# A change to a kernel

A Trainium2 kernel in raw Bass. Each change is traced through the code before it is run; then its result is given, and at the end why.

## The inputs

From the reference program:

~~~python
kernel_name = 'mk_gnn_preln_d4_gnn_r32_91e867'
~~~

The reference program's inputs, by name, type and shape:

~~~text
x: float32 [3125, 96]
src: int32 [100000]
dst: int32 [100000]
edge_attr_32: float32 [100000, 32]
edge_attr_96: float32 [100000, 96]
L1_gnn_W1: float32 [96, 96]
L1_gnn_b1: float32 [96]
L1_gnn_W2: float32 [96, 96]
L1_gnn_b2: float32 [96]
L1_gnn_W3: float32 [96, 96]
L1_gnn_b3: float32 [96]
L2_gnn_W1: float32 [96, 96]
L2_gnn_b1: float32 [96]
L2_gnn_W2: float32 [96, 96]
L2_gnn_b2: float32 [96]
L3_gnn_mW1: float32 [128, 96]
L3_gnn_mb1: float32 [96]
L3_gnn_mW2: float32 [96, 96]
L3_gnn_mb2: float32 [96]
L3_gnn_gW1: float32 [128, 96]
L3_gnn_gb1: float32 [96]
L3_gnn_gW2: float32 [96, 1]
L3_gnn_gb2: float32 [1]
L3_gnn_uW1: float32 [192, 96]
L3_gnn_ub1: float32 [96]
L3_gnn_uW2: float32 [96, 96]
L3_gnn_ub2: float32 [96]
L3_gnn_ln_g: float32 [96]
L3_gnn_ln_b: float32 [96]
~~~

## The kernel

This version passes the check below. Parts that the changes do not touch are left out, as marked.

~~~python
import concourse.bass as bass
from concourse import mybir
from contextlib import ExitStack
N = 3125
D = 96
DE = 32
E = 100000
NP = 125
NT = N // NP
EP = 128
GT = 8
NG = 98
ET = NG * GT
SUB = 4
NPAIR = ET // 2
CW = N + 3
BANK = 512
HOPS = 10
ALPHA = 0.1
BETA = 0.9
THETA = BETA ** HOPS + ALPHA * sum(BETA ** i for i in range(HOPS))
LIFT = 64.0
EPS = 1e-5
LOADS = 25
FAR = 8192.0
SPAN = 64
RING = 7
LAG = 2
KEPT = 6
SLOTS = 3
STEPS = 8191
WIN = 20
NW = -(-N // WIN)
WB = 4
WG = 12
ROUND = 12582912.0
WROW = 28
PAIRS = 65535
GROUPS = [(m, min(4, NT - m)) for m in range(0, NT, 4)]
CHUNKS = [(0, 8), (8, 16), (16, 22), (22, 25)]
F32 = mybir.dt.float32
F16 = mybir.dt.float16
BF16 = mybir.dt.bfloat16
I32 = mybir.dt.int32
ALU = mybir.AluOpType
ACT = mybir.ActivationFunctionType
AX = mybir.AxisListType.X
def spread(ap, n):
    return ap.unsqueeze(2).to_broadcast([ap.shape[0], ap.shape[1], n])
def within(nc, value, most):
    return nc.s_assert_within(value, 0, most, skip_runtime_bounds_check_because=
                              "the tables that the bounds are read from hold it in this range for any edges")
class Chain:
    def __init__(self, engine, sem):
        self.engine, self.sem, self.count = engine, sem, 0
    def __call__(self, instruction):
        self.count += 1
        instruction.then_inc(self.sem, 1)
        self.engine.wait_ge(self.sem, self.count)
def inverse_root(nc, link, act_in, act_out, dve, value, root, inv, tmp, nth):
    dve.sem_inc(act_in, 1)
    dve.wait_ge(act_out, nth)
    link(nc.vector.reciprocal(inv, root))
    link(nc.vector.tensor_tensor(tmp, inv, inv, ALU.mult))
    link(nc.vector.tensor_tensor(tmp, tmp, value, ALU.mult))
    link(nc.vector.tensor_scalar(tmp, tmp, -0.5, 1.5, ALU.mult, ALU.add))
    link(nc.vector.tensor_tensor(inv, inv, tmp, ALU.mult))
def normalize_relu(nc, link, act_in, act_out, dve, x, h, square, s, nth, relu=True):
    mean, var, root, inv, tmp = (s[:, i, :] for i in range(5))
    link(nc.vector.reduce_sum(mean, x, AX))
    link(nc.vector.tensor_scalar(mean, mean, 1.0 / D, None, ALU.mult))
    link(nc.vector.tensor_tensor(h, x, spread(mean, D), ALU.subtract))
    link(nc.vector.tensor_tensor(square, h, h, ALU.mult))
    link(nc.vector.reduce_sum(var, square, AX))
    link(nc.vector.tensor_scalar(var, var, 1.0 / D, EPS, ALU.mult, ALU.add))
    inverse_root(nc, link, act_in, act_out, dve, var, root, inv, tmp, nth)
    if relu:
        link(nc.vector.scalar_tensor_tensor(out=h, in0=h, scalar=0.0, in1=spread(inv, D),
                                            op0=ALU.max, op1=ALU.mult))
    else:
        link(nc.vector.tensor_tensor(h, h, spread(inv, D), ALU.mult))
class Memory:
    def __init__(self, nc, ctx, stage):
        self.nc, self.ctx, self.stage = nc, ctx, stage
    def sb(self, name, shape, dt):
        return self.ctx.enter_context(self.nc.sbuf_tensor(f"{self.stage}_{name}", shape, dt))
    def ps(self, name, shape, dt):
        return self.ctx.enter_context(self.nc.psum_tensor(f"{self.stage}_{name}", shape, dt))
    def sem(self, name):
        return self.ctx.enter_context(self.nc.semaphore(f"{self.stage}_{name}"))
def count_edges(nc, g, x, src, dst, dst_groups):
    with ExitStack() as ctx:
        m = Memory(nc, ctx, "cnt")
        work = g["work"]
        hot = [m.sb(f"hot{i}", [EP, 2 * BANK], F16) for i in range(2)]
        near = m.sb("near", [EP, 2 * BANK], F16)
        iota = work[:, 5 * BANK:5 * BANK + WIN * NT]
        pairs2 = work[:, 6 * BANK:6 * BANK + 256].rearrange("p (c i) -> p c i", i=2)
# ... lines 99 to 105 stand in the diff
        dst_i = low[:, 6000:6000 + ET].bitcast(I32)
        src_i = low[:, 6800:6800 + ET].bitcast(I32)
        src_f = low[:, 7600:7600 + ET]
        high = low[:, 8400:8400 + ET]
        starts = low[:, 9200:9200 + NW + 1]
        starts_far = low[:, 9400:9400 + NW + 1]
        groups_i = low[:NG, 0:1024].bitcast(I32)
        groups_f = low[:NG, 1024:2048]
        tmin = low[:NG, 2048:2048 + GT]
        tmax = low[:NG, 2064:2064 + GT]
        tile_no = low[:NG, 2110:2110 + GT]
        before = low[:, 2600:2728]
        lowest = low[:NG, 2560:2561]
        highest = low[:NG, 2561:2562]
        strides = low[:NG, 2562:2563]
        first = low[:NG, 2800:2800 + NW]
        last = low[:NG, 3000:3000 + NW]
        lo_part = low[:NG, 3200:3200 + NW]
        hi_part = low[:NG, 3400:3400 + NW]
        span = low[:, 3600:3606].rearrange("p (a c) -> p a c", a=2)
        in_lo = low[:NG, 10000:10000 + GT * NW].rearrange("p (j c) -> p j c", c=GT)
        in_hi = low[:NG, 12000:12000 + GT * NW].rearrange("p (j c) -> p j c", c=GT)
        tables_ps = m.ps("tables_ps", [128, 3, BANK], F32)
        sums = m.ps("sums", [128, WB, BANK], F32)
        table_ps = tables_ps[:, 0, :]
        wins_ps = tables_ps[:, 1, :]
        steps_ps = tables_ps[:, 2, :]
        loaded = m.sem("loaded"); made = m.sem("made"); chain = m.sem("chain")
        root_asked = m.sem("root_asked"); root_done = m.sem("root_done")
# ... lines 135 to 141 stand in the diff
        block = ctx.enter_context(nc.Block())
        def slot_parts(of, at):
            slot = within(nc, of.snap(at), BANK)
            return slot, [hot[i][:, bass.ds(slot, WIN * NT)] for i in range(2)], near[:, bass.ds(slot, 256)]
        def windows(of, i, n=WG, lows=False):
            row = wins[0:1, bass.ds(i * WROW, n + 1 + n if lows else n + 1)]
            _, got = nc.values_load_multi_w_load_instructions(
                row, engines=[of], min_val=0, max_val=NW * NPAIR,
                skip_runtime_bounds_check_because="the table is made on the chip from the numbers of pairs")
            return [v & PAIRS for v in got[0:n + 1]], got[n + 1:]
        @block.sync
        def _(sp):
            sp.dma_start(groups_i, dst_groups).then_inc(loaded, 16)
            sp.dma_start(src_i, src).then_inc(loaded, 16)
            sp.dma_start(dst_i, dst).then_inc(loaded, 16)
            sp.dma_start(g["x"][:, :, :], x.rearrange("(t p) d -> p t d", p=NP)).then_inc(loaded, 16)
        @block.gpsimd
        def _(pool):
            nc.gpsimd.iota(first, [[WIN, NW]], base=0, channel_multiplier=0,
                           allow_small_or_imprecise_dtypes=True).then_inc(made, 1)
            nc.gpsimd.iota(last, [[WIN, NW]], base=WIN - 1, channel_multiplier=0,
                           allow_small_or_imprecise_dtypes=True).then_inc(made, 1)
            nc.gpsimd.iota(tile_no, [[1, GT]], base=0, channel_multiplier=GT,
                           allow_small_or_imprecise_dtypes=True).then_inc(made, 1)
            nc.gpsimd.memset(ident[:, :], 0.0).then_inc(placed, 1)
            nc.gpsimd.memset(before, 1.0).then_inc(placed, 1)
            nc.gpsimd.memset(starts, 1.0).then_inc(placed, 1)
            nc.gpsimd.memset(starts_far, 1.0).then_inc(placed, 1)
            nc.gpsimd.memset(zeros, 0.0).then_inc(made, 1)
            pool.wait_ge(placed, 4)
            nc.gpsimd.affine_select(out=ident[:, :], in_=ident[:, :], compare_op=ALU.not_equal, fill=1.0,
                                    base=0, pattern=[[-1, 128]], channel_multiplier=1).then_inc(made, 1)
            nc.gpsimd.affine_select(out=before, in_=before, compare_op=ALU.is_gt, fill=0.0,
                                    base=0, pattern=[[1, 128]], channel_multiplier=-1).then_inc(made, 1)
            nc.gpsimd.affine_select(out=starts, in_=starts, compare_op=ALU.is_gt, fill=0.0,
# ... lines 177 to 183 stand in the diff
            nc.gpsimd.iota(pairs2, [[1, 128], [0, 2]], base=0, channel_multiplier=0,
# ... lines 185 to 200 stand in the diff
                empty(w, j % WB, min(WIN, N - w * WIN), bounds[j + 1])
            act.wait_ge(root_asked, 1)
            nc.scalar.activation(g["s"][:, 2, :], g["s"][:, 1, :], ACT.Sqrt).then_inc(root_done, 1)
        @block.vector
        def _(dve):
            link = Chain(dve, chain)
            dve.wait_ge(loaded, 64)
            dve.wait_ge(made, 11)
            link(nc.vector.tensor_copy(groups_f, groups_i))
            by_tile = groups_f.rearrange("p (c e) -> p c e", c=GT)
            link(nc.vector.tensor_reduce(tmin, by_tile, AX, ALU.min))
            link(nc.vector.tensor_reduce(tmax, by_tile, AX, ALU.max))
            wide = [NG, NW, GT]
            mins = tmin.unsqueeze(1).to_broadcast(wide)
            maxs = tmax.unsqueeze(1).to_broadcast(wide)
            link(nc.vector.tensor_tensor(in_lo, mins, spread(last, GT), ALU.is_le))
            link(nc.vector.tensor_tensor(in_hi, maxs, spread(first, GT), ALU.is_ge))
            link(nc.vector.tensor_tensor(in_lo, in_lo, in_hi, ALU.mult))
            link(nc.vector.tensor_copy(in_hi, in_lo))
            link(nc.vector.tensor_scalar(tile_no, tile_no, 1.0, None, ALU.add))
            numbers = tile_no.unsqueeze(1).to_broadcast(wide)
            link(nc.vector.tensor_tensor(in_hi, in_hi, numbers, ALU.mult))
            link(nc.vector.tensor_scalar(tile_no, tile_no, -(FAR + 1.0), None, ALU.add))
            link(nc.vector.tensor_tensor(in_lo, in_lo, numbers, ALU.mult))
            link(nc.vector.tensor_reduce(lo_part, in_lo, AX, ALU.min))
            nc.vector.tensor_reduce(hi_part, in_hi, AX, ALU.max).then_inc(parts, 1)
            link(nc.vector.tensor_reduce(lowest, tmin, AX, ALU.min))
            link(nc.vector.tensor_reduce(highest, tmax, AX, ALU.max))
            link(nc.vector.tensor_tensor(strides, highest, lowest, ALU.subtract))
            link(nc.vector.tensor_scalar(strides, strides, 1.0 / SPAN, 0.5 / SPAN - 0.5, ALU.mult, ALU.add))
            link(nc.vector.tensor_scalar(strides, strides, ROUND, -ROUND, ALU.add, ALU.add))
            link(nc.vector.tensor_scalar(strides, strides, 1.0, None, ALU.add))
            link(nc.vector.tensor_copy(src_f, src_i))
            link(nc.vector.tensor_scalar(high, src_f, 1.0 / NP, -(NP // 2) / NP, ALU.mult, ALU.add))
            link(nc.vector.tensor_scalar(high, high, ROUND, -ROUND, ALU.add, ALU.add))
            link(nc.vector.scalar_tensor_tensor(out=src_n[:, 0:ET], in0=high, scalar=-float(NP), in1=src_f,
                                                op0=ALU.mult, op1=ALU.add))
            codes = key[:, 0:ET]
            link(nc.vector.tensor_copy(codes, dst_i))
            link(nc.vector.scalar_tensor_tensor(out=codes, in0=codes, scalar=float(NT), in1=high,
                                                op0=ALU.mult, op1=ALU.add))
            link(nc.vector.memset(key[:, ET:ET + 2], -FAR))
            link(nc.vector.memset(src_n[:, ET:ET + 2], 0.0))
            link(nc.vector.memset(ones[:, :], 1.0))
            dve.wait_ge(turned, 1)
            for a, (w0, n) in enumerate(part_w):
                row = span[0:n, a, :]
                link(nc.vector.tensor_reduce(row[:, 0:1], wins_ps[0:n, 256 * a:256 * a + NG], AX, ALU.min))
                link(nc.vector.tensor_reduce(row[:, 1:2], wins_ps[0:n, 256 * a + 128:256 * a + 128 + NG], AX, ALU.max))
                link(nc.vector.tensor_scalar(row[:, 1:2], row[:, 1:2], 1.0, None, ALU.max))
                link(nc.vector.tensor_scalar(row[:, 0:1], row[:, 0:1], FAR, None, ALU.add))
                link(nc.vector.tensor_scalar(row[:, 2:3], row[:, 1:2], -1.0, None, ALU.add))
                link(nc.vector.tensor_tensor(row[:, 0:1], row[:, 0:1], row[:, 2:3], ALU.min))
                link(nc.vector.tensor_tensor(row[:, 1:2], row[:, 1:2], row[:, 0:1], ALU.subtract))
                link(nc.vector.tensor_scalar(row[:, 1:2], row[:, 1:2], 0.5, 0.25, ALU.mult, ALU.add))
                link(nc.vector.tensor_scalar(row[:, 1:2], row[:, 1:2], ROUND, -ROUND, ALU.add, ALU.add))
            dve.sem_inc(spans, 1)
            dve.wait_ge(rows, 1)
            table = wins[:, :].rearrange("a (w k) -> a w k", k=WROW)
            whole, left = NW // WG, NW % WG
            got = wins_ps[0:1, 0:NW + 1]
            low_of = wins_ps[0:1, 160:160 + NW]
            for k in range(WG + 1):
                nc.vector.tensor_copy(table[:, 0:whole, k:k + 1],
                                      got[:, k:k + 1 + WG * (whole - 1)][:, ::WG].unsqueeze(2))
            nc.vector.tensor_copy(table[:, 0:whole, WG + 1:2 * WG + 1],
                                  low_of[:, 0:WG * whole].rearrange("a (w k) -> a w k", k=WG))
            nc.vector.tensor_copy(table[:, whole, 0:left + 1], got[:, WG * whole:NW + 1])
            link(nc.vector.tensor_copy(table[:, whole, left + 1:2 * left + 1], low_of[:, WG * whole:NW]))
            steps = g["steps"][:, :].rearrange("a (n k) -> a n k", k=4)
            bounds = steps_ps[0:1, 0:NG + 1].unsqueeze(2)
            nc.vector.tensor_copy(steps[:, :, 0:1], bounds[:, 0:NG, :])
            nc.vector.tensor_copy(steps[:, :, 1:2], bounds[:, 1:NG + 1, :])
# ... lines 274 to 308 stand in the diff
            link(nc.vector.tensor_copy(g["indeg"][:, :], table_ps[0:NP, 0:NT]))
        @block.tensor
        def _(pe):
            pe.sem_inc(used, 2)
            for b in range(WB):
                pe.sem_inc(emptied[b], 1)
            pe.wait_ge(made, 11)
            pe.wait_ge(parts, 1)
            for a, (w0, n) in enumerate(part_w):
                nc.tensor.transpose(wins_ps[0:n, 256 * a:256 * a + NG], lo_part[:, w0:w0 + n], ident[0:NG, 0:NG])
                end = nc.tensor.transpose(wins_ps[0:n, 256 * a + 128:256 * a + 128 + NG], hi_part[:, w0:w0 + n],
                                          ident[0:NG, 0:NG])
            end.then_inc(turned, 1)
            pe.wait_ge(spans, 1)
            def row(to, column, matrix, start=True, stop=True):
                return nc.tensor.matmul(to, column, matrix, start=start, stop=stop)
            far = part_w[1][1]
            row(wins_ps[0:1, 0:NW + 1], span[:, 0, 1:2], starts, stop=False)
            row(wins_ps[0:1, 0:NW + 1], span[0:far, 1, 1:2], starts_far[0:far, :], start=False)
            row(wins_ps[0:1, 160:288], span[:, 0, 0:1], ident[:, :])
            row(wins_ps[0:1, 288:288 + far], span[0:far, 1, 0:1], ident[0:far, 0:far])
            row(steps_ps[0:1, 0:NG + 1], strides, before[0:NG, 0:NG + 1])
            row(steps_ps[0:1, 128:128 + NG], lowest, ident[0:NG, 0:NG]).then_inc(rows, 1)
            pe.wait_ge(tables, 1)
            at, upto, turn = (pe.alloc_register(k) for k in ("at", "upto", "turn"))
            pe.reg_mov(at, 0)
            pe.reg_mov(turn, 1)
            def gather(nth, b, begin, end):
                pe.reg_mov(upto, end)
                pe.wait_ge(emptied[b], nth)
                nc.tensor.matmul(sums[:, b, 0:WIN * NT], zeros[:, 0:128], zeros[:, 0:WIN * NT],
                                 start=True, stop=True)
                with pe.Fori(begin, upto):
                    slot, hots, nears = slot_parts(pe, at)
                    for i in range(2):
                        pe.wait_ge(ready[i], turn)
                        end_of_pair = nc.tensor.matmul(
                            sums[:, b, 0:WIN * NT], nears.rearrange("p (c i) -> p i c", i=2)[:, i, :], hots[i],
                            start=False, stop=True, skip_group_check=True)
                    end_of_pair.then_inc(used, 1)
                    pe.reg_add(turn, turn, 1)
                    pe.reg_mov(at, slot * -1 + BANK)
            with pe.Fori(0, NW // WG) as i:
                bounds, _ = windows(mybir.EngineType.PE, i)
                for j in range(WG):
                    gather(i * (WG // WB) + (j // WB + 1), j % WB, bounds[j], bounds[j + 1])
            bounds, _ = windows(mybir.EngineType.PE, NW // WG, NW % WG)
            for j in range(NW % WG):
                gather(NW // WG * (WG // WB) + (j // WB + 1), j % WB, bounds[j], bounds[j + 1])
            for b in range(WB):
                pe.wait_ge(emptied[b], NW // WG * (WG // WB) + 1 + (NW % WG + WB - 1 - b) // WB)
            for m0 in range(NT):
                for k in range(NT):
                    at = k * CW + m0 * NP
                    end = nc.tensor.matmul(table_ps[:, m0:m0 + 1], g["counts"][0:NP, at:at + 128], ones[:, :],
                                           start=(k == 0), stop=(k == NT - 1))
            end.then_inc(degrees, 1)
def power_iterations(nc, g):
    with ExitStack() as ctx:
        m = Memory(nc, ctx, "hop")
        counts, x, h, t, s, indeg = (g[k] for k in ("counts", "x", "h", "t", "s", "indeg"))
        half = [g["work"][0:NP, NT * 2 * D * i:NT * 2 * D * (i + 1)].rearrange("p (t d) -> p t d", t=NT)
                for i in range(2)]
        ones = m.sb("ones", [NP, 1], F16)
        outdeg = m.sb("outdeg", [NP, NT], F32)
        degin = m.sb("degin", [NP, NT], F32)
        rc = m.sb("rc", [NP, NT], F32)
        gain = m.sb("gain", [NP, NT], F32)
        sums = m.ps("sums", [128, 8, BANK], F32)
        set_up = m.sem("set_up"); chain = m.sem("chain"); degrees = m.sem("degrees")
        root_asked = m.sem("root_asked"); root_done = m.sem("root_done")
        value = m.sem("value"); high = m.sem("high"); split = m.sem("split"); scaled = m.sem("scaled")
        summed = m.sem("summed"); drained = m.sem("drained")
        block = ctx.enter_context(nc.Block())
        ngr = len(GROUPS)
        @block.scalar
        def _(act):
            def square_root(nth):
                act.wait_ge(root_asked, nth)
                nc.scalar.activation(s[:, 2, :], s[:, 1, :], ACT.Sqrt).then_inc(root_done, 1)
# ... lines 389 to 401 left out
        def _(dve):
# ... lines 403 to 414 left out
            for q, (m0, n) in enumerate(GROUPS):
                dve.wait_ge(high, q + 1)
                nc.vector.tensor_tensor(half[0][:, m0:m0 + n, D:2 * D], t[:, m0:m0 + n, :],
                                        half[0][:, m0:m0 + n, 0:D], ALU.subtract).then_inc(split, 1)
# ... lines 419 to 425 left out
            dve.sem_inc(drained, 2)
            dve.wait_ge(drained, 2)
            def hop(done, to):
                for q, (m0, n) in enumerate(GROUPS):
# ... lines 430 to 439 left out
                    nc.vector.tensor_tensor(half[to][:, m0:m0 + n, D:2 * D], v, half[to][:, m0:m0 + n, 0:D],
                                            ALU.subtract).then_inc(split, 1)
# ... lines 442 to 450 left out
        def _(pe):
# ... lines 452 to 457 left out
            def hop(done, frm):
                for q, (m0, n) in enumerate(GROUPS):
                    g0 = 4 * ((q + frm) % 2)
                    pe.wait_ge(drained, done + (q + 1))
                    for i in range(n):
                        for k in range(NT):
                            if q == 0 and i == 0 and k % 4 == 0:
                                pe.wait_ge(split, done + (k // 4 + 1))
                            at = k * CW + (m0 + i) * NP
                            last = nc.tensor.matmul(sums[:, g0 + i, 0:2 * D], counts[0:NP, at:at + 128],
# ... lines 468 to 472 left out
def transpose_counts(nc, g, stage):
    with ExitStack() as ctx:
# ... lines 475 to 484 left out
        def _(dve):
            nc.vector.tensor_copy(ident[:, :], g["ident"][0:NP, 0:NP]).then_inc(made, 1)
            for c, (a, b, n) in enumerate(chunks):
                dve.wait_ge(full, c + 1)
                got = near[0:NP, c % 4, 0:512].rearrange("p (n w) -> p n w", w=128)[:, 0:n, 0:NP]
                if a is None:
# ... lines 491 to 496 left out
        def _(act):
            for c, (a, b, n) in enumerate(chunks):
                if a is not None:
# ... lines 500 to 504 left out
        def _(pe):
            pe.wait_ge(made, 1)
            for c, (a, b, n) in enumerate(chunks):
                if c >= 4:
                    pe.wait_ge(near_out, c - 3)
                    pe.wait_ge(far_out, c - 3 if chunks[c - 4][0] is not None else far_chunks)
                if a is not None:
                    far_chunks = c + 1
                for i in range(n):
                    at = 128 * i
                    if a is None:
                        last = nc.tensor.transpose(near[0:NP, c % 4, at:at + NP],
                                                   counts[:, b + i, (b + i) * NP:(b + i + 1) * NP], ident[:, :])
                    else:
                        nc.tensor.transpose(near[0:NP, c % 4, at:at + NP],
                                            counts[:, a, (b + i) * NP:(b + i + 1) * NP], ident[:, :])
                        last = nc.tensor.transpose(far[0:NP, c % 4, at:at + NP],
                                                   counts[:, b + i, a * NP:(a + 1) * NP], ident[:, :])
                last.then_inc(full, 1)
def convolutions(nc, g, weights, biases):
    with ExitStack() as ctx:
        m = Memory(nc, ctx, "conv")
        counts, x, h, t, s, indeg = (g[k] for k in ("counts", "x", "h", "t", "s", "indeg"))
        parts = g["work"][0:NP, 0:NT * 3 * D].bitcast(BF16).rearrange("p (t d) -> p t d", t=NT)
        hT = g["work"][0:D, NT * 3 * D:NT * 3 * D + 2000].bitcast(F32).rearrange("p (i w) -> p i w", i=2)
# ... lines 530 to 566 left out
        def _(dve):
# ... lines 568 to 572 left out
            for c in range(3):
                for q, (m0, n) in enumerate(GROUPS):
# ... lines 575 to 580 left out
                    nc.vector.tensor_tensor(h[:, m0:m0 + n, :], t[:, m0:m0 + n, :], parts[:, m0:m0 + n, 0:D],
                                            ALU.subtract).then_inc(rest, 1)
                    dve.wait_ge(second, k + 1)
                    nc.vector.tensor_tensor(parts[:, m0:m0 + n, 2 * D:3 * D], h[:, m0:m0 + n, :],
                                            parts[:, m0:m0 + n, D:2 * D], ALU.subtract).then_inc(split, 1)
# ... lines 586 to 600 left out
        def _(pe):
            pe.wait_ge(loaded, 96)
            for c in range(3):
# ... lines 604 to 628 left out
                for q, (m0, n) in enumerate(GROUPS):
# ... lines 630 to 634 left out
                    for i in range(n):
                        for j in range(NT):
                            if q == 0 and i == 0 and j % 4 == 0:
                                pe.wait_ge(split, c * ngr + j // 4 + 1)
                            at = j * CW + (m0 + i) * NP
                            last = nc.tensor.matmul(sums[:, 4 * (q % 2) + i, 0:3 * D], counts[0:NP, at:at + 128],
                                                    parts[:, j, :], start=(j == 0), stop=(j == NT - 1))
                    last.then_inc(summed, 1)
def group_steps(nc, g, of, group):
    _, (begin, end, base) = nc.values_load_multi_w_load_instructions(
        g["steps"][0:1, group * 4:group * 4 + 3], engines=[of], min_val=0, max_val=NG * (N // SPAN + 1),
        skip_runtime_bounds_check_because="the table is made on the chip from node numbers up to N")
    return begin & STEPS, end & STEPS, base
def message_layer(nc, g, src, dst, edges, w1, b1, w2, b2):
    with ExitStack() as ctx:
# ... lines 650 to 652 left out
        src_i = m.sb("src_i", [EP, ET], I32)
        dst_i = m.sb("dst_i", [EP, ET], I32)
        dst_f = m.sb("dst_f", [EP, ET], F32)
        iota = m.sb("iota", [EP, N + SPAN], F32)
# ... lines 657 to 692 left out
        def _(pool):
            nc.gpsimd.iota(iota[:, :], [[1, N + SPAN]], base=0, channel_multiplier=0,
# ... lines 695 to 698 left out
            for group in range(NG):
                r = group % RING
                pool.wait_ge(group_done, group + 1)
                for k in range(GT):
                    at = group * GT + k
                    nc.gpsimd.indirect_dma_start(
                        out=rows[:, r, k, :], out_offset=None, in_=table,
                        in_offset=bass.IndirectOffsetOnAxis(ap=src_i[:, at:at + 1], axis=0),
                    ).then_inc(rows_ready[r], 16)
        @block.scalar
        def _(act):
# ... lines 710 to 719 left out
            for q, (m0, n) in enumerate(GROUPS):
# ... lines 721 to 723 left out
                nc.scalar.activation(hid[:, q % 2, 0:n * NP], sums[0:D, 2 + q % 2, 0:n * NP], ACT.Relu,
                                     bias=b1_sb[:, 0:1]).then_inc(hidden_out, 1)
# ... lines 726 to 728 left out
        def _(dve):
# ... lines 730 to 734 left out
            def add_edges(group):
                turn, r = divmod(group, RING)
                dve.wait_ge(edge_ready[r], 16 * (turn + 1))
                dve.wait_ge(rows_ready[r], 16 * GT * (turn + 1))
                nc.vector.tensor_tensor(rows[:, r, :, :], rows[:, r, :, :], edge[:, r, :, :],
                                        ALU.add).then_inc(added, 1)
            def sum_messages(group):
                begin, end, base = group_steps(nc, g, mybir.EngineType.DVE, group)
                with dve.Fori(begin, end) as step:
                    at = within(nc, base + (step - begin) * SPAN, N)
                    nodes = iota[:, bass.ds(at, SPAN)].unsqueeze(1).to_broadcast([EP, GT, SPAN])
                    targets = dst_f[:, group * GT:(group + 1) * GT].unsqueeze(2).to_broadcast([EP, GT, SPAN])
                    nc.vector.tensor_tensor(onehot[:, :, :], nodes, targets, ALU.is_equal).then_inc(onehot_ready, 1)
                    to = aggT[:, bass.ds(at, SPAN)]
# ... lines 749 to 751 left out
                dve.sem_inc(group_done, 1)
# ... lines 753 to 767 left out
        def _(pe):
            pe.sem_inc(added, RING)
            pe.sem_inc(group_done, RING)
            pe.sem_inc(step_added, 1)
# ... lines 772 to 778 left out
            for group in range(NG):
                begin, end, _ = group_steps(nc, g, mybir.EngineType.PE, group)
                pe.wait_ge(sent, group + 1)
                with pe.Fori(begin, end) as step:
# ... lines 783 to 801 left out
def gated_layer(nc, g, src, dst, edges_T, mw1, mb1, mw2, mb2, gw1, gb1, gw2, gb2, uw1, ub1, uw2, ub2, ln_g, ln_b, out):
    with ExitStack() as ctx:
        m = Memory(nc, ctx, "gate")
        x, h, s = g["x"], g["h"], g["s"]
        src_i = m.sb("src_i", [EP, ET], I32)
        dst_i = m.sb("dst_i", [EP, ET], I32)
        dst_f = m.sb("dst_f", [EP, ET], F32)
        iota = m.sb("iota", [EP, N + SPAN], F32)
# ... lines 810 to 856 left out
        def _(sp):
# ... lines 858 to 870 left out
            for k in range(4):
                at = 2 * D * k
                sp.dma_start(we[DE * k:DE * (k + 1), at:at + D], mw1[D:D + DE, :]).then_inc(loaded, 16)
                sp.dma_start(we[DE * k:DE * (k + 1), at + D:at + 2 * D], gw1[D:D + DE, :]).then_inc(loaded, 16)
# ... lines 875 to 891 left out
        def _(pool):
            nc.gpsimd.memset(we[:, :], 0.0).then_inc(cleared, 1)
            nc.gpsimd.iota(iota[:, :], [[1, N + SPAN]], base=0, channel_multiplier=0,
# ... lines 895 to 900 left out
            for group in range(NG):
# ... lines 902 to 904 left out
                for k in range(GT):
                    at = group * GT + k
                    nc.gpsimd.indirect_dma_start(
                        out=rows[:, r, k, :], out_offset=None, in_=table,
                        in_offset=bass.IndirectOffsetOnAxis(ap=src_i[:, at:at + 1], axis=0),
                    ).then_inc(rows_ready[r], 16)
            wide = [NP, NT, D]
            nc.gpsimd.tensor_tensor(t[:, :, :], h[:, :, :], ub2_sb[:, :].unsqueeze(1).to_broadcast(wide),
                                    ALU.add).then_inc(biased, 1)
            nc.gpsimd.tensor_tensor(x[:, :, :], x[:, :, :], shift_sb[:, :].unsqueeze(1).to_broadcast(wide),
                                    ALU.add).then_inc(biased, 1)
        @block.scalar
        def _(act):
# ... lines 918 to 935 left out
            def open_gates(group):
                act.wait_ge(gate_sum, group + 1)
                nc.scalar.activation(gate[:, group % 3, :], gate[:, group % 3, :], ACT.Tanh, scale=0.5,
                                     bias=gb2_sb[:, 0:1]).then_inc(gate_out, 1)
            for turn in range(NG + 1):
                if turn < NG:
                    activate(turn)
                if turn:
                    open_gates(turn - 1)
            for q, (m0, n) in enumerate(GROUPS):
# ... lines 946 to 948 left out
                nc.scalar.activation(hid[:, q % 2, 0:n * NP], sums[0:D, q % 2, 0:n * NP], ACT.Gelu,
                                     bias=ub1_sb[:, 0:1]).then_inc(hidden_out, 1)
# ... lines 951 to 953 left out
        def _(dve):
# ... lines 955 to 967 left out
            def add_edges(group):
                turn, r = divmod(group, RING)
                dve.wait_ge(rows_ready[r], 16 * GT * (turn + 1))
# ... lines 971 to 982 left out
            def add_total(slot, nth):
                to = aggT[:, bass.ds(within(nc, dve.snap(stretch[slot]), N), SPAN)]
                upto = dve.snap(due[slot])
                dve.wait_ge(step_added, nth)
                dve.wait_ge(step_summed, upto)
                nc.vector.scalar_tensor_tensor(out=to, in0=total[slot], scalar=0.5, in1=to,
                                               op0=ALU.mult, op1=ALU.add).then_inc(step_added, 1)
            def make_onehots(group):
                slot = group % LAG
                dve.wait_ge(gate_out, group + 1)
                begin, end, base = group_steps(nc, g, mybir.EngineType.DVE, group)
                with dve.Fori(begin, end) as step:
                    add_total(slot, step + 1)
                    at = within(nc, base + (step - begin) * SPAN, N)
                    dve.reg_mov(stretch[slot], at)
                    dve.reg_mov(due[slot], step + 2)
                    nodes = iota[:, bass.ds(at, SPAN)].unsqueeze(1).to_broadcast([EP, GT, SPAN])
# ... lines 1000 to 1002 left out
                    nc.vector.tensor_tensor(hot, nodes, targets, ALU.is_equal).then_inc(onehot_made, 1)
# ... lines 1004 to 1006 left out
                dve.sem_inc(group_done, 1)
                return end
            stretch = [dve.alloc_register(f"stretch{i}") for i in range(LAG)]
            due = [dve.alloc_register(f"due{i}") for i in range(LAG)]
            dve.wait_ge(joined_out, 2)
            for slot in range(LAG):
                dve.reg_mov(stretch[slot], N)
                dve.reg_mov(due[slot], 1)
                link(nc.vector.memset(total[slot], 0.0))
            for turn in range(NG + 2):
                if turn < NG:
                    add_edges(turn)
                if 0 < turn <= NG:
                    sum_gates(turn - 1)
                if turn > 1:
                    steps = make_onehots(turn - 2)
# ... lines 1023 to 1025 left out
            dve.sem_inc(all_summed, 1)
# ... lines 1027 to 1043 left out
            for m0, m1 in CHUNKS:
                d, wide = h[:, m0:m1, :], [NP, m1 - m0, D]
                link(nc.vector.tensor_tensor(d, d, spread(inv[:, m0:m1], D), ALU.mult))
                link(nc.vector.tensor_tensor(d, d, scale_sb[:, :].unsqueeze(1).to_broadcast(wide), ALU.mult))
                nc.vector.tensor_tensor(x[:, m0:m1, :], x[:, m0:m1, :], d, ALU.add).then_inc(written, 1)
        @block.tensor
        def _(pe):
            pe.sem_inc(step_summed, 1)
            pe.sem_inc(step_added, 1)
# ... lines 1053 to 1076 left out
            def mix_edges(group):
# ... lines 1078 to 1080 left out
                b, wide, split = 3 * (group % 2), 4 * 2 * D, BANK // 2
                for half, bank, to, frm, end in ((0, b, 0, 0, BANK), (0, b + 1, 0, BANK, wide),
                                                 (1, b + 1, split, 0, split), (1, b + 2, 0, split, wide)):
                    last = nc.tensor.matmul(sums[:, bank, to:to + end - frm], edge[:, group % SLOTS, half, :],
                                            we[:, frm:end], start=True, stop=True)
                last.then_inc(edge_mixed, 1)
            def sum_messages(group):
                begin, end, _ = group_steps(nc, g, mybir.EngineType.PE, group)
                pe.wait_ge(rows_used, group + 1)
                with pe.Fori(begin, end) as step:
# ... lines 1091 to 1098 left out
            for turn in range(NG + 2):
                if turn + 1 < NG:
                    mix_edges(turn + 1)
                if turn > 1:
                    sum_messages(turn - 2)
# ... lines 1104 to 1124 left out
def build(nc, x, src, dst, dst_groups, weights, biases, edges_96, edges_32, l2, l3, out, probe=None):
    with ExitStack() as ctx:
# ... lines 1127 to 1133 left out
        with ExitStack() as dense:
            m = Memory(nc, dense, "dense")
            g["counts"] = m.sb("counts", [128, NT * CW], F16)
            g["work"] = m.sb("work", [128, 2 * NT * 2 * D], F16)
            g["work32"] = g["work"][:, :].bitcast(F32)
# ... lines 1139 to 1141 left out
            with nc.sbuf_tensor("dense_t", [NP, NT, D], F32) as t:
                g["t"] = t
                transpose_counts(nc, g, "turn")
# ... lines 1145 to 1156 left out
def kernel(**inputs):
# ... lines 1158 to 1164 left out
    arrays = {
        "x": np.asarray(inputs["x"]),
        "src": np.ascontiguousarray(src.reshape(ET, EP).T),
        "dst": np.ascontiguousarray(dst.reshape(ET, EP).T),
# ... lines 1169 to 1184 left out
~~~

## The check

Each version is built for the chip and then run in the instruction-level simulator with its race detector on. The run must end, and the outputs must be finite and agree with the reference within bounds. A version can fail by a data race, a semaphore race, a deadlock, NaN or inf, wrong values, a read of memory that it has not written, or a refusal by the build. The simulator fills memory that was never written with NaN and refuses most reads of bytes that still belong to an earlier tile.

## Change 1, to the kernel above

~~~diff
--- before.py
+++ after.py
@@ -99,7 +99,8 @@
         zeros = work[:, 8 * BANK + 16:9 * BANK + 16]
         key = m.sb("key", [EP, ET + 2], F32)
         src_n = m.sb("src_n", [EP, ET + 2], F16)
-        start_at = m.sb("start_at", [EP, NW], F32)
+        start_at = m.sb("start_at", [EP, NW + 2], F32)
+        own = work[:, 2 * NT * D:2 * NT * D + 4 * (ET + 2)].bitcast(F32).rearrange("p (a c) -> p a c", a=2)
         wins = m.sb("wins", [1, (NW // WG + 1) * WROW], I32)
         ones = m.sb("ones", [NP, 1], F16)
         low = g["counts"][:, :].bitcast(F32)
@@ -135,7 +136,7 @@
         parts = m.sem("parts"); turned = m.sem("turned"); spans = m.sem("spans"); rows = m.sem("rows")
         tables = m.sem("tables"); placed = m.sem("placed"); degrees = m.sem("degrees")
         ready = [m.sem(f"ready{i}") for i in range(2)]
-        used = m.sem("used")
+        used = m.sem("used"); shifted = m.sem("shifted"); begun = m.sem("begun")
         emptied = [m.sem(f"emptied{b}") for b in range(WB)]
         ident = g["ident"]
         part_w = [(0, 128), (128, NW - 128)]
@@ -177,7 +178,7 @@
                                     base=0, pattern=[[1, NW + 1]], channel_multiplier=-1).then_inc(made, 1)
             nc.gpsimd.affine_select(out=starts_far, in_=starts_far, compare_op=ALU.is_gt, fill=0.0,
                                     base=-128, pattern=[[1, NW + 1]], channel_multiplier=-1).then_inc(made, 1)
-            nc.gpsimd.iota(start_at[:, :], [[-WIN * NT, NW]], base=0, channel_multiplier=0,
+            nc.gpsimd.iota(start_at[:, :], [[-WIN * NT, NW + 2]], base=0, channel_multiplier=0,
                            allow_small_or_imprecise_dtypes=True).then_inc(made, 1)
             nc.gpsimd.iota(iota, [[1, WIN * NT]], base=0, channel_multiplier=0,
                            allow_small_or_imprecise_dtypes=True).then_inc(made, 1)
@@ -185,16 +186,23 @@
                            allow_small_or_imprecise_dtypes=True).then_inc(made, 1)
         @block.scalar
         def _(act):
-            def empty(w, b, wide, end):
+            def shift_keys(w, j):
+                nc.scalar.activation(own[:, j % 2, :], key[:, :], ACT.Identity,
+                                     bias=start_at[:, bass.ds(w, 1)]).then_inc(shifted, 1)
+            def empty(w, b, wide, end, j=None):
                 act.wait_ge(used, end + 2)
+                if j is not None:
+                    shift_keys(w + 2, j)
                 to = g["counts"][0:NP, :].rearrange("p (h w) -> p h w", w=CW)[:, :, bass.ds(w * WIN, wide)]
                 got = sums[0:NP, b, 0:WIN * NT].rearrange("p (t h) -> p h t", h=NT)[:, :, 0:wide]
                 nc.scalar.activation(to, got, ACT.Copy).then_inc(emptied[b], 1)
             act.wait_ge(tables, 1)
+            for j in range(2):
+                shift_keys(j, j)
             with act.Fori(0, NW // WG) as i:
                 bounds, _ = windows(mybir.EngineType.Activation, i)
                 for j in range(WG):
-                    empty(i * WG + j, j % WB, WIN, bounds[j + 1])
+                    empty(i * WG + j, j % WB, WIN, bounds[j + 1], j)
             bounds, _ = windows(mybir.EngineType.Activation, NW // WG, NW % WG)
             for j in range(NW % WG):
                 w = NW - NW % WG + j
@@ -274,35 +282,37 @@
             link(nc.vector.tensor_copy(steps[:, :, 2:3], steps_ps[0:1, 128:128 + NG].unsqueeze(2)))
             nc.vector.memset(g["counts"][:, :].rearrange("p (t w) -> p t w", w=CW)[:, :, N:CW], 0.0).then_inc(tables, 1)
             dve.wait_ge(tables, 1)
-            at, tile, band, upto, turn = (dve.alloc_register(k) for k in ("at", "tile", "band", "upto", "turn"))
+            at, tile, upto, turn = (dve.alloc_register(k) for k in ("at", "tile", "upto", "turn"))
             dve.reg_mov(at, 0)
             dve.reg_mov(turn, 1)
-            def compare(w, begin, end, lo):
+            def compare(w, j, begin, end, lo):
+                nth = dve.snap(w + 1)
                 dve.reg_mov(tile, lo)
-                dve.reg_mov(band, w)
                 dve.reg_mov(upto, end)
+                dve.wait_ge(shifted, nth)
+                dve.sem_inc(begun, 1)
                 with dve.Fori(begin, upto):
                     dve.wait_ge(used, turn)
                     slot, hots, nears = slot_parts(dve, at)
                     now = within(nc, dve.snap(tile), ET - 1)
                     low = src_n[:, bass.ds(now, 2)].unsqueeze(1).to_broadcast([EP, 128, 2])
                     nc.vector.tensor_tensor(nears.rearrange("p (c i) -> p c i", i=2), pairs2, low, ALU.is_equal)
-                    base = start_at[:, bass.ds(within(nc, dve.snap(band), NW - 1), 1)]
-                    nc.vector.tensor_scalar(hots[0], iota, key[:, 0:ET][:, bass.ds(now, 1)], base,
-                                            ALU.subtract, ALU.is_equal).then_inc(ready[0], 1)
-                    code = key[:, 1:ET + 1][:, bass.ds(now, 1)]
+                    codes = own[:, j % 2, :]
+                    nc.vector.tensor_scalar(hots[0], iota, codes[:, 0:ET][:, bass.ds(now, 1)], None,
+                                            ALU.is_equal).then_inc(ready[0], 1)
+                    code = codes[:, 1:ET + 1][:, bass.ds(now, 1)]
                     dve.reg_add(turn, turn, 1)
                     dve.reg_mov(tile, now + 2)
                     dve.reg_mov(at, slot * -1 + BANK)
-                    nc.vector.tensor_scalar(hots[1], iota, code, base,
-                                            ALU.subtract, ALU.is_equal).then_inc(ready[1], 1)
+                    nc.vector.tensor_scalar(hots[1], iota, code, None, ALU.is_equal).then_inc(ready[1], 1)
             with dve.Fori(0, NW // WG) as i:
                 bounds, lows = windows(mybir.EngineType.DVE, i, lows=True)
                 for j in range(WG):
-                    compare(i * WG + j, bounds[j], bounds[j + 1], lows[j])
+                    compare(i * WG + j, j, bounds[j], bounds[j + 1], lows[j])
             bounds, lows = windows(mybir.EngineType.DVE, NW // WG, NW % WG, lows=True)
             for j in range(NW % WG):
-                compare(NW - NW % WG + j, bounds[j], bounds[j + 1], lows[j])
+                compare(NW - NW % WG + j, j, bounds[j], bounds[j + 1], lows[j])
+            dve.wait_ge(shifted, NW // WG * WG + 2)
             normalize_relu(nc, link, root_asked, root_done, dve, g["x"][:, :, :], g["h"][:, :, :],
                            g["work32"][0:NP, NT * D:2 * NT * D].rearrange("p (t d) -> p t d", d=D), g["s"], 1)
             dve.wait_ge(degrees, 1)
~~~

### Trace

1. The diff in order.
- `start_at` grows to `[EP, NW + 2]`. `own`, two fp32 rows of ET+2, is cut out of `work`.
- New semaphores `shifted` and `begun`.
- The gpsimd `iota` fills NW+2 columns of `start_at`.
- ScalarE gains `shift_keys`, called twice up front and once inside each looped `empty`.
- VectorE's `compare` loses the `band` register, waits on `shifted`, increments `begun`, and reads `own[:, j % 2, :]` with one scalar.
- A wait for `shifted` is added before `normalize_relu`.

2. Sizes. ET = 98·8 = 784, so ET+2 = 786. NW = ceil(3125/20) = 157, NW // WG = 13, NW % WG = 1. The slice of `work` starts at 2·25·96 = 4800 and is 4·786 = 3144 fp16 long, ending at 7944. `work` has 9600 columns. The bitcast gives 1572 fp32, which splits as 2 × 786. Byte offset 9600 is a multiple of 4.

3. Does `own` lie over another live part of `work`? `iota` is 2560..3060, `pairs2` is 3072..3328 and `zeros` is 4112..4624; all end before 4800. The square scratch of `normalize_relu`, `work32[0:NP, 2400:4800]`, is fp16 columns 4800..9600, so it covers `own` entirely. That is carried to step 9.

4. Space: `start_at` grows by 8 bytes per partition, 628 to 636. The large printed items are `counts` 156400, `work` 19200, `x` and `h` likely 9600 each, `hot` 4096, `near` 2048, `key` 3144, `src_n` 1572, `wins` 1568, `steps` 1568, and `ident` 512. With `start_at` 636 that makes 209944, and small tables bring it to about 210.6 KB, against about 208 KiB (about 212,800 bytes). Some allocations are on unprinted lines, but 628 and 636 both pad to 640 at 32 bytes, so the growth is negligible.

5. First trips on ScalarE. `act.wait_ge(tables, 1)` precedes both initial shifts. `tables` is incremented by VectorE after the linked writes of `key` (`codes`, then `memset(key[:, ET:ET + 2], -FAR)`), and each `link` waits for completion. VectorE also waited `made` 11, which includes the `start_at` iota. So `key` and all columns of `start_at` are written before the read. `shift_keys(0,0)` writes slot 0 with key − 0, and `shift_keys(1,1)` writes slot 1 with key − 500. `shifted` becomes 2.

6. VectorE at w=0 waits `shifted >= 1`, and at w=1 waits `>= 2`. In-order ScalarE increments carry completion, so value w+1 means shift w has landed. For w=2 the wait is 3, and the third increment is the shift made inside `empty(0)`. The slot is j % 2; WG = 12 is even, so j % 2 equals w % 2 across loop trips, and w=12 uses slot 0 as `empty(10)` wrote it.

7. Can the shift for w+2 overwrite slot w % 2 while VectorE still reads it? `empty(w)` waits `used >= end + 2`. The tensor engine starts `used` at 2 and adds one per pair, after waiting on `ready[0]` and `ready[1]` for that turn; those come from the two `tensor_scalar` reads of `own`. When `used` equals end+2, all `end` pairs up to window w are consumed, so every read of that slot by window w is complete.
A window without pairs would weaken this. The span code takes `row 1 = max(.., 1)`, `row 0 = min(.., row 1 - 1)`, so the difference is at least 1; 0.5·1 + 0.25 = 0.75 rounds to 1. Every window has a pair, and window w+1 lives in the other slot. The overwrite is ordered.

8. Middle and last trips. At i=6, j=5, w=77: the shift index is 79, slot 1, and `compare(79)` has j = 79 − 72 = 7, slot 1. At i=12, j=11, w=155: the index is 157, inside 159 columns. The tail window 156 has j=0, slot 0, written by `empty(154)` with j=10, and waits `shifted >= 157`. Total increments are 2 + 156 = 158. The tail `empty` leaves `j=None` and makes no shift.

9. The overlap of step 3: `dve.wait_ge(shifted, NW // WG * WG + 2)` is 158, exactly the total, so the unused shift of index 157 has landed before the square scratch is written. The last VectorE reads of `own` are on the same engine, and `normalize_relu` places three completion-waited instructions before `square` is written. VectorE is strict FIFO by the Trainium skill's TensorE page, so those reads precede the completed later instructions. The overlap closes.

10. Does a cycle arise? VectorE's window w needs `empty(w-2)`, which needs the tensor engine's window w−2, fed by VectorE's window w−2. The tensor engine's window w needs `emptied` from w−4. The arrows between windows point to earlier windows, and windows 0 and 1 are seeded; within a window the waits for `used` and `ready` are unchanged by the diff. In `empty`, the shift stands before the copy but waits on nothing further. No cycle.

11. `begun` is incremented by VectorE and no printed line waits on it. Does its absence from a wait lose an order? Step 7 already gives that order through `used`, so it is inert. `shifted` has one incrementing engine and rising thresholds, so no wait can be met by a foreign increment.

12. Values. The old form was (iota − key) == −500w; the new form is iota == key − 500w. Codes stay at or below 3125·25 = 78125 and 500·157 = 78500, so fp32 is exact. The Trainium skill's ScalarE page gives `func(scale * in + bias)` with a per-partition bias pointer, and the identity function is in every set. The padding −8192 − 500w never equals 0..499. `codes[:, 1:ET + 1]` at now = 783 reads column 784, which the shift writes since it covers all 786.

13. Operands: the scalar is `[128, 1]` fp32 and the stream fp16, with `None` as the second scalar as in other calls. All start at partition 0. The dynamic bias index runs 2..157. In the tail, `dve.snap(w + 1)` receives the plain integer 157; the other printed snaps take registers. Whether an integer is accepted is not decided by the printed lines, and it remains the one builder doubt.

14. Weighing: the riskiest new access is ScalarE's rewrite of an `own` slot two windows ahead, closed by `act.wait_ge(used, end + 2)` with non-empty windows; the scratch overlap is closed by the wait for 158. No race, hang, wrong value or unwritten read follows from any step. The forecast is that the version passes, with a small doubt over `snap` of an integer.

Verdict before the run: it passes the check (chance of passing: 84 in 100).

### Result

The version passed the check. It also gave the right result on a Trainium2 chip.

## Why change 1 passed

A near version failed with a data race:

~~~text
RaceCondition: Single-core race (core 0)
WRITE(dense_work) without proper synchronization with prior op WRITE(dense_work) which is Activation instruction #313, but this WRITE is only synchronized with Activation instructions through #311.
Prior Instruction I-343 : ACT Activation out=[dt.float32@dense_work_set+3186:[[4800, 128], [1, 786]]] in=[dt.float32@cnt_key_set:[[786, 128], [1, 786]], dt.float32@cnt_start_at_set:R[Activation_tmp_341][[159, 128], [1, 1]], 1, 0] func=ActivationFunctionType.Identity  update:S[cnt_shifted]++1
[cut]
~~~

From that version to this one:

~~~diff
--- before.py
+++ after.py
@@ -313,4 +313,5 @@
             for j in range(NW % WG):
                 compare(NW - NW % WG + j, j, bounds[j], bounds[j + 1], lows[j])
+            dve.wait_ge(shifted, NW // WG * WG + 2)
             normalize_relu(nc, link, root_asked, root_done, dve, g["x"][:, :, :], g["h"][:, :, :],
                            g["work32"][0:NP, NT * D:2 * NT * D].rearrange("p (t d) -> p t d", d=D), g["s"], 1)
~~~

The easiest place to break is the reuse of `work`. `own` covers fp16 columns 4800 to 7944, which on partitions 0 to 124 lie inside the square scratch `g["work32"][0:NP, NT * D:2 * NT * D]`, columns 4800 to 9600, which `normalize_relu` writes.

VectorE's last `compare`, window 156, waits for `shifted` at 157. ScalarE makes 2 + 156 = 158 shifts, and `empty` for window 155 makes the last one, index 157, into slot 1. No `compare` uses it. `dve.wait_ge(shifted, NW // WG * WG + 2)` waits for 13·12 + 2 = 158, so that write has landed before the scratch is written.

The near version lacks only this line. Its message names an Identity write at fp32 offset 3186 = 2400 + 786, which is slot 1. With two initial shifts and then a shift and a copy per window, shift 156 is Activation 311 and shift 157 is 313, matching "only synchronized with Activation instructions through #311". The later write is likely the square write; the message does not name it.

The deciding rule, from the code and the message, is that a last write nobody reads must still be ordered before another engine reuses its bytes, here by a wait. Rewrites of `own` inside the loop are ordered by `act.wait_ge(used, end + 2)`, since `used` reaches that value only after the tensor engine has taken every pair up to window w.

The trace in hindsight. The forecast was right. Step 9 decided it, using the overlap found in step 3 and the total of 158 from step 8: the trace saw that the unused shift 157 must land before the scratch is written, which is the fault of the near version. Step 7 closed the other real risk with the wait for `used` at `end + 2`.

No step that carries the forecast is found false, but one remark is. Step 3 says that the scratch covers `own` entirely: it does so in columns, but the scratch has 125 partitions and `own` has 128. Step 4 rested partly on unprinted allocations and guessed the small tables and the padding; the successful build settles the space. Step 13 left open whether `dve.snap(w + 1)` takes the integer 157 in the tail; the pass settles that the build accepts it. Step 11 was right that no printed line waits on `begun`.

To carry over. When a producer is made to run ahead into scratch that a later phase reuses, count its total writes, including the trailing ones no consumer reads, and check that the later phase is ordered after all of them, as by a wait for that total, rather than only after the last one consumed.
